# A change to a kernel

A Trainium2 kernel in Tile for eight cores. Each change is traced through the code before it is run; then its result is given, and at the end why.

## The inputs

From the reference program:

~~~python
kernel_name = 'mk_prb_d2_jaxref_r8_9daaf6'
~~~

The reference program's inputs, by name, type and shape, before any split over the cores:

~~~text
L0_attn_encodings: bfloat16 [8, 512, 128]
L0_attn_attn_w: bfloat16 [384, 128]
L0_attn_attn_b: bfloat16 [384]
L0_attn_out_w: bfloat16 [128, 128]
L0_attn_out_b: bfloat16 [128]
L0_ffn_w_fc: bfloat16 [512, 128]
L0_ffn_b_fc: bfloat16 [512]
L0_ffn_w_proj: bfloat16 [128, 512]
L0_ffn_b_proj: bfloat16 [128]
L1_attn_Wq: bfloat16 [128, 128]
L1_attn_Wkv: bfloat16 [256, 128]
L1_attn_Wo: bfloat16 [128, 128]
L1_ffn_Wg: bfloat16 [8, 128, 512]
L1_ffn_Wu: bfloat16 [8, 128, 512]
L1_ffn_Wd: bfloat16 [8, 512, 128]
~~~

## The kernel

This version passes the check below. Lines that stand in the diff are not repeated here, as marked.

~~~python
import ml_dtypes
import numpy as np
import concourse.tile as tile
from concourse import mybir
F32 = mybir.dt.float32
BF16 = mybir.dt.bfloat16
I32 = mybir.dt.int32
AF = mybir.ActivationFunctionType
ALU = mybir.AluOpType
AX = mybir.AxisListType
P = 128
T = 4
H = 16
NE = 8
FT = 4
SCALE = 8.0 ** -0.5
LN_EPS = 1e-5
# ... lines 18 to 23 stand in the diff
    ident = np.eye(P, dtype=np.float32)
    p = np.arange(P)
    mask = np.zeros((P, 4, P), np.float32)
    for j in range(4):
        mask[(p // 8) % 4 == j, j, :] = 1.0
    return np.concatenate([ident, mask.reshape(P, 4 * P)], axis=1).astype(ml_dtypes.bfloat16)
def kernel(tc, ins, outs):
    nc = tc.nc
    out = outs[0]
    x_in = ins["L0_attn_encodings"]
    cst_d = nc.inline_tensor(_consts(), name="kconsts")
    import contextlib
# ... lines 36 to 71 stand in the diff
        nc.sync.dma_start(out=w1[:, 3, :], in_=ins["L1_attn_Wo"][:, :])
# ... lines 73 to 290 stand in the diff
~~~

## The check

Each version is built for the chip and then run in the instruction-level simulator with its race detector on. The run must end, and the outputs must be finite and agree with the reference within bounds. A version can fail by a data race, a semaphore race, a deadlock, NaN or inf, wrong values, a read of memory that it has not written, or a refusal by the build. The simulator fills memory that was never written with NaN and refuses most reads of bytes that still belong to an earlier tile. Tile gives a tile its slot at its first write; tiles of one tag take their slots in the order in which the code first writes them, while other ready work may be reordered; a deadlock over slots is found when the kernel is built.

## Change 1, to the kernel above

~~~diff
--- before.py
+++ after.py
@@ -18,6 +18,7 @@
 DEN_EPS = 1e-8
 EXP_SET = "natural_log_exp_and_others"
 GROUP = [list(range(8))]
+MB = 3
 def input_shard_spec():
     return {"L0_attn_encodings": (("core_a", "core_b", "hbm"), None, None)}
 def _consts():
@@ -36,36 +37,33 @@
     with contextlib.ExitStack() as ctx:
         cp = ctx.enter_context(tc.sbuf_pool(name="cp", bufs=1))
         wk = ctx.enter_context(tc.sbuf_pool(name="wk", bufs=2))
-        pp = ctx.enter_context(tc.sbuf_pool(name="pp", bufs=6))
+        pp = ctx.enter_context(tc.sbuf_pool(name="pp", bufs=7))
         ps_s = ctx.enter_context(tc.psum_pool(name="ps_s", bufs=2))
         ps_v = ctx.enter_context(tc.psum_pool(name="ps_v", bufs=1))
-        ps_a = ctx.enter_context(tc.psum_pool(name="ps_a", bufs=1))
-        ps_m = ctx.enter_context(tc.psum_pool(name="ps_m", bufs=2))
+        ps_m = ctx.enter_context(tc.psum_pool(name="ps_m", bufs=MB))
+        ctx.enter_context(tc.manual_schedule())
         def ct(name, shape, dt=BF16):
             return cp.tile(shape, dt, name=name)
         xb = ct("xb", [P, T, P])
         nc.sync.dma_start(out=xb[:], in_=x_in[0].rearrange("(t p) d -> p t d", p=P))
+        w0 = ct("w0", [P, 4, P])
+        nc.sync.dma_start(out=w0[:, 0:3, :], in_=ins["L0_attn_attn_w"].rearrange("(c p) i -> p c i", p=P))
         cst = ct("cst", [P, 5 * P])
         nc.sync.dma_start(out=cst[:], in_=cst_d[:, :])
         ident = cst[:, 0:P]
-        maskrep = cst[:, P:]
-        w0 = ct("w0", [P, 4, P])
-        aw = ins["L0_attn_attn_w"].rearrange("(h c d) i -> c h d i", h=H, c=3)
-        for c in range(3):
-            nc.sync.dma_start(out=w0[:, c, :], in_=aw[c])
-        nc.sync.dma_start(out=w0[:, 3, :], in_=ins["L0_attn_out_w"][:, :])
-        ab = ct("ab", [P, 3])
-        abv = ins["L0_attn_attn_b"].rearrange("(h c d) -> c h d", h=H, c=3)
-        for c in range(3):
-            nc.sync.dma_start(out=ab[:, c : c + 1], in_=abv[c])
+        mask3 = cst[:, P:].rearrange("p (j q) -> p j q", j=4)
+        brow = ct("brow", [1, 9 * P])
+        def row(name):
+            return ins[name].rearrange("(o n) -> o n", o=1)
+        nc.sync.dma_start(out=brow[:, 0 : 3 * P], in_=row("L0_attn_attn_b"))
         wfc = ct("wfc", [P, T, P])
         nc.sync.dma_start(out=wfc[:], in_=ins["L0_ffn_w_fc"].rearrange("(t p) d -> p t d", p=P))
+        nc.sync.dma_start(out=brow[:, 3 * P : 7 * P], in_=row("L0_ffn_b_fc"))
         wpj = ct("wpj", [P, 4 * P])
         nc.sync.dma_start(out=wpj[:], in_=ins["L0_ffn_w_proj"][:, :])
-        brow = ct("brow", [1, 6 * P])
-        nc.sync.dma_start(out=brow[:, 0 : 4 * P], in_=ins["L0_ffn_b_fc"].rearrange("(o n) -> o n", o=1))
-        nc.sync.dma_start(out=brow[:, 4 * P : 5 * P], in_=ins["L0_ffn_b_proj"].rearrange("(o n) -> o n", o=1))
-        nc.sync.dma_start(out=brow[:, 5 * P :], in_=ins["L0_attn_out_b"].rearrange("(o n) -> o n", o=1))
+        nc.sync.dma_start(out=w0[:, 3, :], in_=ins["L0_attn_out_w"][:, :])
+        nc.sync.dma_start(out=brow[:, 7 * P : 8 * P], in_=row("L0_ffn_b_proj"))
+        nc.sync.dma_start(out=brow[:, 8 * P :], in_=row("L0_attn_out_b"))
         w1 = ct("w1", [P, 4, P])
         nc.sync.dma_start(out=w1[:, 0, :], in_=ins["L1_attn_Wq"][:, :])
         nc.sync.dma_start(out=w1[:, 1:3, :], in_=ins["L1_attn_Wkv"].rearrange("(c p) d -> p c d", p=P))
@@ -73,218 +71,485 @@
         wg = ct("wg", [P, NE, FT * P])
         wu = ct("wu", [P, NE, FT * P])
         wd = ct("wd", [P, NE, FT, P])
-        nc.gpsimd.dma_start(out=wg[:], in_=ins["L1_ffn_Wg"].rearrange("e d f -> d e f"))
-        nc.gpsimd.dma_start(out=wu[:], in_=ins["L1_ffn_Wu"].rearrange("e d f -> d e f"))
-        nc.gpsimd.dma_start(out=wd[:], in_=ins["L1_ffn_Wd"].rearrange("e (p c) d -> p e c d", c=FT))
+        nc.sync.dma_start(out=wu[:], in_=ins["L1_ffn_Wu"].rearrange("e d f -> d e f"))
+        nc.sync.dma_start(out=wg[:], in_=ins["L1_ffn_Wg"].rearrange("e d f -> d e f"))
+        nc.sync.dma_start(out=wd[:], in_=ins["L1_ffn_Wd"].rearrange("e (p c) d -> p e c d", c=FT))
         nc.scalar.preload_act_table_set(EXP_SET)
         epst = ct("epst", [P, 1], F32)
         nc.vector.memset(epst[:], LN_EPS)
-        ones = ct("ones", [P, P])
+        ones = ct("ones", [P, 4 * P])
         nc.vector.memset(ones[:], 1.0)
-        def transpose4(dst, srcs, eng):
-            n = len(srcs)
-            pt = ps_m.tile([P, 2 * 512], BF16, name="pt", tag="m")
+        one1 = ones[0:1, 0:P]
+        held = [0]
+        def mtile(name, dt=F32):
+            held[0] += 1
+            assert held[0] <= MB, name
+            return ps_m.tile([P, 512 if dt == F32 else 1024], dt, name=name, tag="m")
+        def mfree():
+            held[0] -= 1
+        def room(k=1):
+            return held[0] + k <= MB
+        bg = []
+        def add(prio, gen):
+            bg.append([prio, len(bg), gen])
+            bg.sort(key=lambda g: (g[0], g[1]))
+        def slot(width=3):
+            for g in list(bg[:width]):
+                try:
+                    next(g[2])
+                except StopIteration:
+                    bg.remove(g)
+        def drain(pred):
+            n = 0
+            while not pred():
+                slot(4)
+                n += 1
+                assert n < 2000
+        done = set()
+        def transposes(pt, srcs):
             for i, s in enumerate(srcs):
                 nc.tensor.transpose(pt[:, i * P : (i + 1) * P], s, ident)
-            if eng == "act":
-                nc.scalar.copy(dst, pt[:, 0 : n * P])
-            else:
-                nc.vector.tensor_copy(dst, pt[:, 0 : n * P])
         def quant_scale(src3, nb, nm):
-            am = wk.tile([P, nb], F32, name=f"am_{nm}", tag="am")
+            am = wk.tile([P, nb], F32, name=f"am_{nm}", tag="am", bufs=4)
             nc.vector.tensor_reduce(am[:], src3, axis=AX.X, op=ALU.max, apply_absolute_value=True)
+            yield
             nc.vector.tensor_scalar(am[:], am[:], 2.0**-126, None, op0=ALU.max)
             ai = am[:].bitcast(I32)
+            yield
             nc.vector.tensor_scalar(ai, ai, 0x7F800000, None, op0=ALU.bitwise_and)
-            mg = wk.tile([P, nb], F32, name=f"mg_{nm}", tag="mg")
+            yield
+            mg = wk.tile([P, nb], F32, name=f"mg_{nm}", tag="mg", bufs=4)
             nc.vector.tensor_scalar(mg[:], am[:], 1.5 * 2.0**20, None, op0=ALU.mult)
+            yield
             return mg
-        def quant(dst3, src3, nb, nm, eng):
-            mg = quant_scale(src3, nb, nm)
+        def quant(dst3, src3, nb, nm, e1, e2):
+            mg = yield from quant_scale(src3, nb, nm)
             mb = mg[:].unsqueeze(2).broadcast_to([P, nb, 32])
-            tmp = wk.tile([P, nb, 32], F32, name=f"qt_{nm}", tag="qt")
-            eng.tensor_tensor(tmp[:], src3, mb, op=ALU.add)
-            eng.tensor_tensor(dst3, tmp[:], mb, op=ALU.subtract)
+            tmp = wk.tile([P, nb, 32], F32, name=f"qt_{nm}", tag="qt", bufs=4)
+            e1.tensor_tensor(tmp[:], src3, mb, op=ALU.add)
+            yield
+            e2.tensor_tensor(dst3, tmp[:], mb, op=ALU.subtract)
+            yield
         def b32(ap):
             return ap.rearrange("p (b k) -> p b k", k=32)
-        def ln_stats(srcs, nm):
-            n = len(srcs)
-            mv = wk.tile([P, n, 2], F32, name=f"mv_{nm}", tag="mv")
-            for i, s in enumerate(srcs):
-                st = wk.tile([P, 6], F32, name=f"st_{nm}{i}", tag="st")
-                nc.vector.bn_stats(st[:], s)
-                nc.vector.bn_aggr(mv[:, i, :], st[:])
-            rs = wk.tile([P, n], F32, name=f"rs_{nm}", tag="rs")
-            nc.scalar.activation(rs[:], mv[:, :, 1], AF.Ln, bias=epst[:])
-            nc.scalar.activation(rs[:], rs[:], AF.Exp, scale=-0.5)
-            return mv, rs
-        mv0, rs0 = ln_stats([xb[:, t, :] for t in range(T)], "l0")
-        xn = ct("xn", [P, T, P], F32)
-        xnb = ct("xnb", [P, T, P])
-        for t in range(T):
-            nc.vector.tensor_scalar(xn[:, t, :], xb[:, t, :], mv0[:, t, 0:1], rs0[:, t : t + 1], op0=ALU.subtract, op1=ALU.mult)
-        nc.vector.tensor_copy(xnb[:], xn[:])
+        def flat(t3):
+            return t3[:].rearrange("p c d -> p (c d)")
+        def bn(src, mv, nm):
+            st = wk.tile([P, 6], F32, name=f"st_{nm}", tag="st", bufs=4)
+            nc.vector.bn_stats(st[:], src)
+            nc.vector.bn_aggr(mv, st[:])
         w0T = ct("w0T", [P, 4, P])
-        transpose4(w0T[:].rearrange("p c d -> p (c d)"), [w0[:, c, :] for c in range(4)], "act")
-        wfq = ct("wfq", [P, T, P])
-        quant(b32(wfq[:].rearrange("p t d -> p (t d)")), b32(wfc[:].rearrange("p t d -> p (t d)")), 16, "wf", nc.gpsimd)
-        wpq = ct("wpq", [P, 4 * P])
-        quant(b32(wpq[:]), b32(wpj[:]), 16, "wp", nc.gpsimd)
-        wfT = ct("wfT", [P, T * P])
-        transpose4(wfT[:], [wfq[:, c, :] for c in range(4)], "act")
-        wpT = ct("wpT", [P, 4, P])
-        transpose4(wpT[:].rearrange("p c d -> p (c d)"), [wpq[:, c * P : (c + 1) * P] for c in range(4)], "act")
         w1T = ct("w1T", [P, 4, P])
-        transpose4(w1T[:].rearrange("p c d -> p (c d)"), [w1[:, c, :] for c in range(4)], "act")
+        wTs = [w0T, w1T]
         xnT = [ct(f"xnT{l}", [P, T * P]) for l in range(2)]
-        transpose4(xnT[0][:], [xnb[:, t, :] for t in range(T)], "dve")
         kT = [ct(f"kT{l}", [P, T * P]) for l in range(2)]
         qm = [ct(f"qm{l}", [P, T, 4 * P]) for l in range(2)]
         va = [ct(f"va{l}", [P, T, H * 9]) for l in range(2)]
         for l in range(2):
             nc.gpsimd.memset(va[l][:], 1.0)
-        def qkv(l, t0, nt, wT):
-            n = nt * P
-            sl = slice(t0 * P, t0 * P + n)
-            pk = ps_m.tile([P, 512], F32, name=f"pk{l}_{t0}", tag="m")
-            nc.tensor.matmul(pk[:, 0:n], wT[:, 1, :], xnT[l][:, sl], start=True, stop=True)
+        xn = ct("xn", [P, T, P], F32)
+        xnb = ct("xnb", [P, T, P])
+        xq = ct("xq", [P, T * P])
+        xqT = ct("xqT", [P, T * P])
+        wfq = ct("wfq", [P, T, P])
+        wfT = ct("wfT", [P, T * P])
+        wpq = ct("wpq", [P, 4 * P])
+        wpT = ct("wpT", [P, 4, P])
+        hg = ct("hg", [P, T, 512], F32)
+        xres = ct("xres", [P, T, P], F32)
+        x1 = ct("x1", [P, T, P], F32)
+        y1 = ct("y1", [P, T, P], F32)
+        rec = ct("rec", [P, 2, T, H], F32)
+        qb = brow[0:1, 0 : 3 * P].rearrange("o (h c d) -> o c h d", h=H, c=3)
+        def mm_k(l, t, n):
+            pk = mtile(f"pk{l}_{t}")
+            sl = slice(t * P, (t + n) * P)
             if l == 0:
-                nc.vector.tensor_scalar(kT[l][:, sl], pk[:, 0:n], ab[:, 1:2], None, op0=ALU.add)
-            else:
-                nc.vector.tensor_copy(kT[l][:, sl], pk[:, 0:n])
-            pq = ps_m.tile([P, 512], F32, name=f"pq{l}_{t0}", tag="m")
-            nc.tensor.matmul(pq[:, 0:n], wT[:, 0, :], xnT[l][:, sl], start=True, stop=True)
-            for t in range(nt):
-                pqb = pq[:, t * P : (t + 1) * P].unsqueeze(1).broadcast_to([P, 4, P])
-                mk = maskrep.rearrange("p (j q) -> p j q", j=4)
-                o = qm[l][:, t0 + t, :].rearrange("p (j q) -> p j q", j=4)
+                nc.tensor.matmul(pk[:, 0 : n * P], bq2[0:1, P : 2 * P], ones[0:1, 0 : n * P], start=True, stop=False)
+            nc.tensor.matmul(pk[:, 0 : n * P], wTs[l][:, 1, :], xnT[l][:, sl], start=l == 1, stop=True)
+            return pk
+        def mm_q(l, t, n):
+            pq = mtile(f"pq{l}_{t}")
+            sl = slice(t * P, (t + n) * P)
+            if l == 0:
+                nc.tensor.matmul(pq[:, 0 : n * P], bq2[0:1, 0:P], ones[0:1, 0 : n * P], start=True, stop=False)
+            nc.tensor.matmul(pq[:, 0 : n * P], wTs[l][:, 0, :], xnT[l][:, sl], start=l == 1, stop=True)
+            return pq
+        def mm_v(l, t, n):
+            pv = mtile(f"pvv{l}_{t}")
+            for i in range(n):
+                o = pv[:, i * P : (i + 1) * P]
                 if l == 0:
-                    nc.vector.scalar_tensor_tensor(o, pqb, ab[:, 0:1], mk, op0=ALU.add, op1=ALU.mult)
-                else:
-                    nc.vector.tensor_tensor(o, pqb, mk, op=ALU.mult)
-            pv = ps_m.tile([P, 512], F32, name=f"pvv{l}_{t0}", tag="m")
-            for t in range(nt):
-                nc.tensor.matmul(pv[:, t * P : (t + 1) * P], xnT[l][:, (t0 + t) * P : (t0 + t + 1) * P], wT[:, 2, :], start=True, stop=True)
-            o = va[l][:, t0 : t0 + nt, :].rearrange("p t (h e) -> p (t h) e", e=9)[:, :, 0:8]
-            nc.vector.tensor_copy(o, pv[:, 0:n].rearrange("p (th e) -> p th e", e=8))
-        qkv(0, 0, T, w0T)
-        xq = ct("xq", [P, T * P])
-        quant(b32(xq[:]), b32(xn[:].rearrange("p t d -> p (t d)")), 16, "xq", nc.vector)
-        xqT = ct("xqT", [P, T * P])
-        transpose4(xqT[:], [xq[:, t * P : (t + 1) * P] for t in range(T)], "dve")
-        hg = ct("hg", [P, T, 512], F32)
-        for t in range(T):
-            pf = ps_m.tile([P, 512], F32, name=f"pf{t}", tag="m")
-            nc.tensor.matmul(pf[:], xqT[:, t * P : (t + 1) * P], wfT[:], start=True, stop=False)
-            nc.tensor.matmul(pf[:], ones[0:1, :], brow[0:1, 0 : 4 * P], start=False, stop=True)
-            nc.scalar.activation(hg[:, t, :], pf[:], AF.Gelu)
-        bvr = ct("bvr", [P, P])
-        nc.vector.tensor_scalar(bvr[:], ones[:], ab[:, 2:3], None, op0=ALU.mult)
-        pb = ps_m.tile([P, 512], F32, name="pb", tag="m")
-        nc.tensor.matmul(pb[:, 0:P], bvr[:], w0T[:, 3, :], start=True, stop=False)
-        nc.tensor.matmul(pb[:, 0:P], ones[0:1, :], brow[0:1, 4 * P : 5 * P], start=False, stop=False)
-        nc.tensor.matmul(pb[:, 0:P], ones[0:1, :], brow[0:1, 5 * P :], start=False, stop=True)
-        bbc = ct("bbc", [P, P], F32)
-        nc.vector.tensor_copy(bbc[:], pb[:, 0:P])
-        xres = ct("xres", [P, T, P], F32)
-        for t in range(T):
-            nc.gpsimd.tensor_tensor(xres[:, t, :], xb[:, t, :], bbc[:], op=ALU.add)
-        def ffn_back(t):
+                    nc.tensor.matmul(o, one1, bq2[0:1, 2 * P :], start=True, stop=False)
+                nc.tensor.matmul(o, xnT[l][:, (t + i) * P : (t + i + 1) * P], wTs[l][:, 2, :], start=l == 1, stop=True)
+            return pv
+        def ev_k(l, t, n, pk, eng):
+            dst = kT[l][:, t * P : (t + n) * P]
+            eng(dst, pk[:, 0 : n * P])
+            mfree()
+        def ev_q(l, t, pq, i):
+            pqb = pq[:, i * P : (i + 1) * P].unsqueeze(1).broadcast_to([P, 4, P])
+            nc.vector.tensor_tensor(qm[l][:, t + i, :].rearrange("p (j q) -> p j q", j=4), pqb, mask3, op=ALU.mult)
+        def ev_v(l, t, n, pv, eng):
+            o = va[l][:, t : t + n, :].rearrange("p t (h e) -> p (t h) e", e=9)[:, :, 0:8]
+            eng(o, pv[:, 0 : n * P].rearrange("p (th e) -> p th e", e=8))
+            mfree()
+        dve_copy = nc.vector.tensor_copy
+        act_copy = nc.scalar.copy
+        bq2 = ct("bq2", [1, 3 * P])
+        mv0 = ct("mv0", [P, T, 2], F32)
+        rs0 = ct("rs0", [P, T], F32)
+        nc.gpsimd.tensor_copy(bq2[:].rearrange("o (c h d) -> o c h d", c=3, h=H), qb)
+        pw = mtile("pw0", BF16)
+        transposes(pw, [w0[:, c, :] for c in range(3)])
+        bn(xb[:, 0, :], mv0[:, 0, :], "x0")
+        nc.scalar.activation(rs0[:, 0:1], mv0[:, 0:1, 1], AF.Ln, bias=epst[:])
+        nc.scalar.activation(rs0[:, 0:1], rs0[:, 0:1], AF.Exp, scale=-0.5)
+        for t in range(1, T):
+            bn(xb[:, t, :], mv0[:, t, :], f"x{t}")
+        nc.scalar.activation(rs0[:, 1:], mv0[:, 1:, 1], AF.Ln, bias=epst[:])
+        nc.scalar.activation(rs0[:, 1:], rs0[:, 1:], AF.Exp, scale=-0.5)
+        nc.scalar.copy(w0T[:, 0:3, :].rearrange("p c (h d) -> p c h d", h=H), pw[:, 0 : 3 * P].rearrange("p (h c d) -> p c h d", h=H, c=3))
+        mfree()
+        def ln0(dst, t):
+            nc.vector.tensor_scalar(dst[:, t, :], xb[:, t, :], mv0[:, t, 0:1], rs0[:, t : t + 1], op0=ALU.subtract, op1=ALU.mult)
+        ln0(xnb, 0)
+        px = mtile("px0", BF16)
+        transposes(px, [xnb[:, 0, :]])
+        act_copy(xnT[0][:, 0:P], px[:, 0:P])
+        mfree()
+        ln0(xnb, 1)
+        q0, k0 = mm_q(0, 0, 1), mm_k(0, 0, 1)
+        ev_q(0, 0, q0, 0)
+        mfree()
+        ev_k(0, 0, 1, k0, act_copy)
+        v0 = mm_v(0, 0, 1)
+        ev_v(0, 0, 1, v0, act_copy)
+        def g_qkv0(t, n):
+            for i in range(n):
+                if t + i > 1:
+                    ln0(xnb, t + i)
+            yield
+            while not room():
+                yield
+            px = mtile(f"px{t}", BF16)
+            transposes(px, [xnb[:, t + i, :] for i in range(n)])
+            yield
+            dve_copy(xnT[0][:, t * P : (t + n) * P], px[:, 0 : n * P])
+            mfree()
+            yield
+            while not room(2):
+                yield
+            pq, pk = mm_q(0, t, n), mm_k(0, t, n)
+            yield
+            for i in range(n):
+                ev_q(0, t, pq, i)
+                yield
+            mfree()
+            ev_k(0, t, n, pk, dve_copy)
+            done.add(("qk0", t))
+            yield
+            while not room():
+                yield
+            pv = mm_v(0, t, n)
+            yield
+            ev_v(0, t, n, pv, dve_copy)
+            for i in range(n):
+                done.add(("qkv0", t + i))
+        def g_xq():
+            for t in range(T):
+                ln0(xn, t)
+                yield
+            yield from quant(b32(xq[:]), b32(flat(xn)), 16, "xq", nc.vector, nc.vector)
+            while not room():
+                yield
+            px = mtile("pxq", BF16)
+            transposes(px, [xq[:, t * P : (t + 1) * P] for t in range(T)])
+            yield
+            dve_copy(xqT[:], px[:, 0 : 4 * P])
+            mfree()
+            done.add("xq")
+        def g_wf():
+            yield from quant(b32(flat(wfq)), b32(flat(wfc)), 16, "wf", nc.gpsimd, nc.gpsimd)
+            yield
+            while not room():
+                yield
+            px = mtile("pwf", BF16)
+            transposes(px, [wfq[:, c, :] for c in range(4)])
+            yield
+            dve_copy(wfT[:], px[:, 0 : 4 * P])
+            mfree()
+            done.add("wf")
+        def g_res():
+            while not room():
+                yield
+            pb = mtile("pb")
+            nc.tensor.matmul(pb[:, 0:P], one1, brow[0:1, 7 * P : 8 * P], start=True, stop=False)
+            nc.tensor.matmul(pb[:, 0:P], one1, brow[0:1, 8 * P :], start=False, stop=True)
+            yield
+            bbc = ct("bbc", [P, P], F32)
+            dve_copy(bbc[:], pb[:, 0:P])
+            mfree()
+            yield
+            for t in range(T):
+                nc.gpsimd.tensor_tensor(xres[:, t, :], xb[:, t, :], bbc[:], op=ALU.add)
+                yield
+            done.add("res")
+        def g_wT(src, dst, key):
+            while not room():
+                yield
+            px = mtile(f"p{key}", BF16)
+            transposes(px, src)
+            yield
+            dve_copy(dst, px[:, 0 : len(src) * P])
+            mfree()
+            done.add(key)
+        def g_wp():
+            yield from quant(b32(wpq[:]), b32(wpj[:]), 16, "wp", nc.gpsimd, nc.gpsimd)
+            yield
+            yield from g_wT([wpq[:, c * P : (c + 1) * P] for c in range(4)], flat(wpT), "wp")
+        def g_ffn(t):
             hq = wk.tile([P, 512], BF16, name=f"hq{t}", tag="hq")
-            quant(b32(hq[:]), b32(hg[:, t, :]), 16, f"h{t}", nc.vector)
+            yield from quant(b32(hq[:]), b32(hg[:, t, :]), 16, f"h{t}", nc.vector, nc.vector)
+            while not (room() and "wp" in done and "res" in done):
+                yield
+            px = mtile(f"phT{t}", BF16)
+            transposes(px, [hq[:, c * P : (c + 1) * P] for c in range(4)])
+            yield
             hT = wk.tile([P, 512], BF16, name=f"hT{t}", tag="hT")
-            transpose4(hT[:], [hq[:, c * P : (c + 1) * P] for c in range(4)], "dve")
-            pj = ps_m.tile([P, 512], F32, name=f"pj{t}", tag="m")
+            dve_copy(hT[:], px[:, 0 : 4 * P])
+            mfree()
+            yield
+            while not room():
+                yield
+            pj = mtile(f"pj{t}")
             for c in range(4):
                 nc.tensor.matmul(pj[:, 0:P], hT[:, c * P : (c + 1) * P], wpT[:, c, :], start=(c == 0), stop=(c == 3))
+            yield
             nc.vector.tensor_tensor(xres[:, t, :], pj[:, 0:P], xres[:, t, :], op=ALU.add)
-        den = ct("den", [P, 2, T, H], F32)
-        rec = ct("rec", [P, 2, T, H], F32)
-        def attention(l, t):
-            pv = ps_v.tile([P, 512], F32, name=f"pv{l}_{t}", tag="pv")
-            order = [t] + list(range(t))
-            first = True
-            for n, kt in enumerate(order):
-                for u in range(2):
-                    sc = ps_s.tile([P, 2, 512], F32, name=f"sc{l}_{t}_{kt}_{u}", tag="sc")
-                    for ii in range(2):
-                        r = slice(32 * (2 * u + ii), 32 * (2 * u + ii) + 32)
-                        nc.tensor.matmul(sc[:, ii, :], kT[l][r, kt * P : (kt + 1) * P], qm[l][r, t, :], start=True, stop=True)
-                    pe = pp.tile([P, 2, 512], BF16, name=f"pe{l}_{t}_{kt}_{u}", tag="pe")
-                    nc.scalar.activation(pe[:], sc[:], AF.Exp, scale=SCALE)
-                    if kt == t:
-                        pe3 = pe[:].rearrange("p a (j q) -> p (a j) q", q=P)
-                        nc.gpsimd.affine_select(pe3, pe3, pattern=[[0, 8], [1, P]], compare_op=ALU.is_ge, fill=0.0, base=0, channel_multiplier=-1)
-                    for ii in range(2):
-                        for j in range(4):
-                            h = 4 * (2 * u + ii) + j
-                            last = n == len(order) - 1 and h == H - 1
-                            nc.tensor.matmul(pv[:, h * 9 : h * 9 + 9], pe[:, ii, j * P : (j + 1) * P], va[l][:, kt, h * 9 : h * 9 + 9], start=first, stop=last, skip_group_check=True)
-                            first = False
+            mfree()
+            done.add(("ffn", t))
+        pvt = {}
+        def norm(l, t):
+            pv = pvt.pop((l, t))
             p9 = pv[:, 0 : H * 9].rearrange("p (h e) -> p h e", e=9)
-            dsl, rsl = den[:, l, t, :], rec[:, l, t, :]
-            nc.vector.tensor_copy(dsl, p9[:, :, 8])
+            rsl = rec[:, l, t, :]
             if l == 1:
-                nc.vector.scalar_tensor_tensor(dsl, dsl, DEN_EPS, dsl, op0=ALU.mult, op1=ALU.add)
-            nc.vector.reciprocal(rsl, dsl)
+                dsl = wk.tile([P, H], F32, name=f"den{t}", tag="den")
+                nc.vector.tensor_copy(dsl[:], p9[:, :, 8])
+                nc.vector.scalar_tensor_tensor(dsl[:], dsl[:], DEN_EPS, dsl[:], op0=ALU.mult, op1=ALU.add)
+                nc.vector.reciprocal(rsl, dsl[:])
+            else:
+                nc.vector.reciprocal(rsl, p9[:, :, 8])
             o = wk.tile([P, P], BF16, name=f"ao{l}_{t}", tag="ao")
             nc.vector.tensor_tensor(o[:].rearrange("p (h e) -> p h e", e=8), p9[:, :, 0:8], rsl.unsqueeze(2).broadcast_to([P, H, 8]), op=ALU.mult)
+            return o
+        def g_chain(l, t, o):
+            while not room():
+                yield
+            px = mtile(f"poT{l}{t}", BF16)
+            transposes(px, [o[:]])
+            yield
             oT = wk.tile([P, P], BF16, name=f"aoT{l}_{t}", tag="aoT")
-            transpose4(oT[:], [o[:]], "dve")
-            return oT
-        nc.scalar.preload_act_table_set(EXP_SET)
-        x1 = ct("x1", [P, T, P], F32)
-        def mid(t):
-            oT = attention(0, t)
-            pa = ps_a.tile([P, 512], F32, name=f"pa0_{t}", tag="pa")
-            nc.tensor.matmul(pa[:, 0:P], oT[:], w0T[:, 3, :], start=True, stop=True)
+            dve_copy(oT[:], px[:, 0:P])
+            mfree()
+            yield
+            while not (room() and ("ow" if l == 0 else "w1") in done and (l == 1 or ("ffn", t) in done)):
+                yield
+            pa = mtile(f"pa{l}{t}")
+            nc.tensor.matmul(pa[:, 0:P], oT[:], wTs[l][:, 3, :], start=True, stop=True)
+            yield
+            if l == 1:
+                nc.vector.tensor_tensor(y1[:, t, :], pa[:, 0:P], x1[:, t, :], op=ALU.add)
+                mfree()
+                done.add(("y1", t))
+                return
             nc.vector.tensor_tensor(x1[:, t, :], pa[:, 0:P], xres[:, t, :], op=ALU.add)
-            mv, rs = ln_stats([x1[:, t, :]], f"l1_{t}")
+            mfree()
+            mv = wk.tile([P, 2], F32, name=f"mv1_{t}", tag="mv1")
+            bn(x1[:, t, :], mv[:], f"y{t}")
+            yield
+            rs = wk.tile([P, 1], F32, name=f"rs1_{t}", tag="rs1")
+            nc.scalar.activation(rs[:], mv[:, 1:2], AF.Ln, bias=epst[:])
+            yield
+            nc.scalar.activation(rs[:], rs[:], AF.Exp, scale=-0.5)
+            yield
             xn1 = wk.tile([P, P], BF16, name=f"xn1_{t}", tag="xn1")
-            nc.vector.tensor_scalar(xn1[:], x1[:, t, :], mv[:, 0, 0:1], rs[:, 0:1], op0=ALU.subtract, op1=ALU.mult)
-            transpose4(xnT[1][:, t * P : (t + 1) * P], [xn1[:]], "dve")
-            qkv(1, t, 1, w1T)
-        for t in range(T):
-            ffn_back(t)
-            mid(t)
-        y1 = ct("y1", [P, T, P], F32)
-        for t in range(T):
-            oT = attention(1, t)
-            pa = ps_a.tile([P, 512], F32, name=f"pa1_{t}", tag="pa")
-            nc.tensor.matmul(pa[:, 0:P], oT[:], w1T[:, 3, :], start=True, stop=True)
-            nc.vector.tensor_tensor(y1[:, t, :], pa[:, 0:P], x1[:, t, :], op=ALU.add)
+            nc.vector.tensor_scalar(xn1[:], x1[:, t, :], mv[:, 0:1], rs[:], op0=ALU.subtract, op1=ALU.mult)
+            yield
+            while not (room() and "w1" in done):
+                yield
+            px = mtile(f"px1{t}", BF16)
+            transposes(px, [xn1[:]])
+            yield
+            dve_copy(xnT[1][:, t * P : (t + 1) * P], px[:, 0:P])
+            mfree()
+            done.add(("xn1T", t))
+            yield
+            while not room(2):
+                yield
+            pq, pk = mm_q(1, t, 1), mm_k(1, t, 1)
+            yield
+            ev_q(1, t, pq, 0)
+            mfree()
+            ev_k(1, t, 1, pk, dve_copy)
+            done.add(("qk1", t))
+            yield
+            while not room():
+                yield
+            pv = mm_v(1, t, 1)
+            yield
+            ev_v(1, t, 1, pv, dve_copy)
+            done.add(("qkv1", t))
+            for u in PRE:
+                add(30 + t, g_upre(t, u))
+        upre = {}
+        PRE = (1, 3)
+        def mm_gate(dst, w, e, t):
+            we = w[:, e, :].rearrange("p (f c) -> p c f", c=FT)
+            xt = xnT[1][:, t * P : (t + 1) * P]
+            for c in range(FT):
+                nc.tensor.matmul(dst[:, c * P : (c + 1) * P], we[:, c, :], xt, start=True, stop=True)
+        def g_upre(t, u):
+            up = ct(f"upre{t}_{u}", [P, 2, 512])
+            for ii in range(2):
+                while not room():
+                    yield
+                pu = mtile(f"pu{t}_{u}_{ii}")
+                mm_gate(pu, wu, 2 * u + ii, t)
+                yield
+                dve_copy(up[:, ii, :], pu[:])
+                mfree()
+                yield
+            upre[(t, u)] = up
+        units = []
+        for l in range(2):
+            for t in range(T):
+                for n, kt in enumerate([t] + list(range(t))):
+                    for u in range(2):
+                        units.append((l, t, kt, u))
+        def qk(unit):
+            l, t, kt, u = unit
+            drain(lambda: (l, t) == (0, 0) or (f"qk{l}", t) in done or (f"qkv{l}", t) in done)
+            sc = ps_s.tile([P, 2, 512], F32, name=f"sc{l}_{t}_{kt}_{u}", tag="sc")
+            for ii in range(2):
+                r = slice(32 * (2 * u + ii), 32 * (2 * u + ii) + 32)
+                nc.tensor.matmul(sc[:, ii, :], kT[l][r, kt * P : (kt + 1) * P], qm[l][r, t, :], start=True, stop=True)
+            return sc
+        left = {}
+        for un in units:
+            left[un[:2]] = left.get(un[:2], 0) + 1
+        def pv_mm(unit, pe):
+            l, t, kt, u = unit
+            drain(lambda: (l, t) == (0, 0) or (f"qkv{l}", t) in done)
+            first = (l, t) not in pvt
+            if first:
+                pvt[(l, t)] = ps_v.tile([P, 512], F32, name=f"pv{l}_{t}", tag="pv")
+            pv = pvt[(l, t)]
+            left[(l, t)] -= 1
+            for ii in range(2):
+                for j in range(4):
+                    h = 4 * (2 * u + ii) + j
+                    nc.tensor.matmul(pv[:, h * 9 : h * 9 + 9], pe[:, ii, j * P : (j + 1) * P], va[l][:, kt, h * 9 : h * 9 + 9], start=first, stop=left[(l, t)] == 0 and ii == 1 and j == 3, skip_group_check=True)
+                    first = False
+            if left[(l, t)] == 0:
+                o = norm(l, t)
+                add(t if l == 0 else 20 + t, g_chain(l, t, o))
+        add(10, g_qkv0(1, 1))
+        add(11, g_xq())
+        add(12, g_wf())
+        add(13, g_qkv0(2, 2))
+        add(14, g_wT([w0[:, 3, :]], w0T[:, 3, :], "ow"))
+        add(15, g_wp())
+        add(15, g_res())
+        add(16, g_wT([w1[:, c, :] for c in range(4)], flat(w1T), "w1"))
+        def gelu_phase():
+            drain(lambda: "xq" in done and "wf" in done and held[0] == 0)
+            for t in range(T):
+                pf = ps_m.tile([P, 512], F32, name=f"pf{t}", tag="m")
+                nc.tensor.matmul(pf[:], one1, brow[0:1, 3 * P : 7 * P], start=True, stop=False)
+                nc.tensor.matmul(pf[:], xqT[:, t * P : (t + 1) * P], wfT[:], start=False, stop=True)
+                nc.scalar.activation(hg[:, t, :], pf[:], AF.Gelu)
+                add(17, g_ffn(t))
+            nc.scalar.preload_act_table_set(EXP_SET)
+        pend = []
+        nxt = qk(units[0])
+        for n, un in enumerate(units):
+            if un == (0, 2, 2, 0):
+                gelu_phase()
+            sc = nxt
+            if n + 1 < len(units):
+                nxt = qk(units[n + 1])
+            l, t, kt, u = un
+            pe = pp.tile([P, 2, 512], BF16, name=f"pe{l}_{t}_{kt}_{u}", tag="pe")
+            nc.scalar.activation(pe[:], sc[:], AF.Exp, scale=SCALE)
+            age = 1
+            if kt == t:
+                pe3 = pe[:].rearrange("p a (j q) -> p (a j) q", q=P)
+                nc.gpsimd.affine_select(pe3, pe3, pattern=[[0, 8], [1, P]], compare_op=ALU.is_ge, fill=0.0, base=0, channel_multiplier=-1)
+                age = 3
+            slot()
+            pend.append((n + age, un, pe))
+            for p in [p for p in pend if p[0] <= n]:
+                pend.remove(p)
+                pv_mm(p[1], p[2])
+            slot()
         every = [ct(f"ev{t}", [P, 8, P]) for t in range(T)]
         outv = out.rearrange("r (t p) d -> t p r d", p=P)
-        def moe(t):
-            py = ps_a.tile([P, 512], F32, name=f"py{t}", tag="pa")
-            xt = xnT[1][:, t * P : (t + 1) * P]
-            for u in range(NE // 2):
-                gp = ps_s.tile([P, 2, 512], F32, name=f"gp{t}_{u}", tag="sc")
-                ups = []
+        munits = [(t, u) for t in range(T) for u in range(NE // 2)]
+        def gate(unit):
+            t, u = unit
+            drain(lambda: ("xn1T", t) in done)
+            gp = ps_s.tile([P, 2, 512], F32, name=f"gp{t}_{u}", tag="sc")
+            for ii in range(2):
+                mm_gate(gp[:, ii, :], wg, 2 * u + ii, t)
+            return gp
+        pys = {}
+        def down(unit, hh):
+            t, u = unit
+            if t not in pys:
+                pys[t] = ps_v.tile([P, 512], F32, name=f"py{t}", tag="pv")
+            py = pys[t]
+            for ii in range(2):
+                e = 2 * u + ii
+                for c in range(FT):
+                    nc.tensor.matmul(py[:, 0:P], hh[:, ii, c * P : (c + 1) * P], wd[:, e, c, :], start=(e == 0 and c == 0), stop=(e == NE - 1 and c == FT - 1))
+            if u == NE // 2 - 1:
+                drain(lambda: ("y1", t) in done)
+                ob = wk.tile([P, P], BF16, name=f"ob{t}", tag="ob", bufs=4)
+                nc.vector.tensor_tensor(ob[:], py[:, 0:P], y1[:, t, :], op=ALU.add)
+                with tc.collective(replica_groups=GROUP, shared_outs=[every[t][:]], sems=1) as cc:
+                    (recv,) = cc.sems
+                    cc.remote_dma_broadcast_einops(every[t][:], ob[:], remote_sem=recv, repeat="R p f -> S p R f")
+                    cc.wait_inc(recv, 16, acquire=[every[t][:]])
+                nc.sync.dma_start(out=outv[t], in_=every[t][:])
+        for p in list(pend):
+            slot()
+            pv_mm(p[1], p[2])
+        nxt = gate(munits[0])
+        prev = None
+        for n, un in enumerate(munits):
+            t, u = un
+            gp = nxt
+            sg = wk.tile([P, 2, 512], BF16, name=f"sg{t}_{u}", tag="sg", bufs=3)
+            nc.scalar.activation(sg[:], gp[:], AF.Silu)
+            if n + 1 < len(munits):
+                nxt = gate(munits[n + 1])
+            slot()
+            hh = wk.tile([P, 2, 512], BF16, name=f"hh{t}_{u}", tag="hh", bufs=3)
+            if u in PRE:
+                drain(lambda: (t, u) in upre)
+                nc.vector.tensor_tensor(flat(hh), flat(sg), flat(upre[(t, u)]), op=ALU.mult)
+            else:
                 for ii in range(2):
-                    e = 2 * u + ii
-                    wge = wg[:, e, :].rearrange("p (f c) -> p c f", c=FT)
-                    for c in range(FT):
-                        nc.tensor.matmul(gp[:, ii, c * P : (c + 1) * P], wge[:, c, :], xt, start=True, stop=True)
-                sg = wk.tile([P, 2, 512], BF16, name=f"sg{t}_{u}", tag="sg", bufs=3)
-                nc.scalar.activation(sg[:], gp[:], AF.Silu)
-                for ii in range(2):
-                    e = 2 * u + ii
-                    wue = wu[:, e, :].rearrange("p (f c) -> p c f", c=FT)
-                    up = ps_m.tile([P, 512], F32, name=f"up{t}_{e}", tag="m")
-                    for c in range(FT):
-                        nc.tensor.matmul(up[:, c * P : (c + 1) * P], wue[:, c, :], xt, start=True, stop=True)
-                    hh = wk.tile([P, 512], BF16, name=f"hh{t}_{e}", tag="hh", bufs=3)
-                    nc.vector.tensor_tensor(hh[:], sg[:, ii, :], up[:], op=ALU.mult)
-                    for c in range(FT):
-                        nc.tensor.matmul(py[:, 0:P], hh[:, c * P : (c + 1) * P], wd[:, e, c, :], start=(e == 0 and c == 0), stop=(e == NE - 1 and c == FT - 1))
-            ob = wk.tile([P, P], BF16, name=f"ob{t}", tag="ob", bufs=4)
-            nc.vector.tensor_tensor(ob[:], py[:, 0:P], y1[:, t, :], op=ALU.add)
-            return ob
-        for t in range(T):
-            ob = moe(t)
-            with tc.collective(replica_groups=GROUP, shared_outs=[every[t][:]], sems=1) as cc:
-                (recv,) = cc.sems
-                cc.remote_dma_broadcast_einops(every[t][:], ob[:], remote_sem=recv, repeat="R p f -> S p R f")
-                cc.wait_inc(recv, 16, acquire=[every[t][:]])
-            nc.sync.dma_start(out=outv[t], in_=every[t][:])
+                    drain(lambda: room())
+                    up = mtile(f"up{t}_{u}_{ii}")
+                    mm_gate(up, wu, 2 * u + ii, t)
+                    nc.vector.tensor_tensor(hh[:, ii, :], sg[:, ii, :], up[:], op=ALU.mult)
+                    mfree()
+            if prev is not None:
+                down(*prev)
+            slot()
+            prev = (un, hh)
+        down(*prev)
+        assert not bg, bg
~~~

### Trace

1. The diff in order.
 - `MB = 3` is new.
 - `pp` goes from 6 to 7 slots, `ps_a` goes away, `ps_m` gets `MB` banks, and `tc.manual_schedule()` is entered.
 - Loads of `w0`, `brow` (now `[1, 9*P]`) and `cst` are reordered. The q/k/v split moves from the DMA to the copies. The expert weights move to the sync queue.
 - `ones` widens to `[P, 4*P]`.
 - `mtile`/`mfree`/`room` count tag `m`. `bg`, `add`, `slot`, `drain` and `done` interleave generators at trace time.
 - `am`, `mg`, `qt`, `st` get `bufs=4`. `hq`, `hT`, `ao`, `aoT`, `xn1`, `den`, `mv1`, `rs1` keep the pool's 2.
 - QKV, FFN, norm, chain, attention units and MoE are rewritten. `py` moves to tag `pv`.

2. PSUM space. `ps_s` takes 2 slots of `[P, 2, 512]` F32, 4 banks. `ps_v` takes 1 and `ps_m` takes 3. The sum is 8, exactly the 8 banks the Trainium skill gives. A BF16 tile of 1024 elements is 2048 bytes, one bank. Legal.

3. Is the bias add legal? `bq2` is written by `nc.gpsimd.tensor_copy`, SBUF to SBUF, before the first `mm_q`. `mm_k` for l = 0 opens with `start=True, stop=False` and closes with `start=l == 1`, which is False. For l = 1 the single matmul starts. In `mm_v` each 128-column group opens and closes before the next begins, so clearing the bank's bits loses no open sum. The values hold.

4. Head permutation. Weight row `(h, c, d)` becomes column `(h c d)` of `pw` after the transpose, and the scalar copy rearranges it to `p c h d`. `qb` views `(h c d)` as `o c h d` and `bq2` is written in the same order. They agree.

5. `pv` groups. Only the first matmul of (l, t) carries `start`. The bits of the rest of the bank are then clear, and each 9-column head overwrites first and adds later. Units of one t may arrive diagonal-late, but the sum does not care. The last use sets `left` to 0 and calls `norm`. Sound.

6. Tag `m`: can more than 3 be live? Every `mtile` asserts `held <= MB`. `gelu_phase` bypasses it, but first drains to `held[0] == 0`, and each `pf` has its reader directly after its write. That tag is guarded. The 2-slot tags in `wk` have no such counter, so their live ranges need a trace.

7. Tag `aoT`, held from `dve_copy(oT[:], px[:, 0:P])` to the matmul into `pa`. That matmul stands behind `while not (room() and ... ("ffn", t) in done)` for l = 0. So `aoT0_0` stays live until ffn 0 is done. The question is whether `aoT0_1` and `aoT0_2` are written before that. The slots are run by hand; s counts `slot` calls.
 - n = 0: s1, s2 advance qkv0(1), xq, wf.
 - n = 1: `qk(units[2])` drains until `("qk0", 1)`, s3 to s6 with width 4; qkv0(2,2) reaches its q/k matmuls. s7, s8 finish qkv0(1).
 - n = 2: wf finishes, and "ow" starts (s9, s10).
 - n = 3: xq finds no room once, then gets it; "ow" finishes. wp step 1 (s11, s12).
 - n = 4: xq and qkv0(2,2) finish. Unit 1 (age 3) arrives, `left[(0,0)]` reaches 0, and chain(0,0) is added with priority 0 (s13, s14).
 - n = 5: s15 writes `aoT0_0`. s16 finds ffn 0 not done and polls.
 - n = 6: `gelu_phase` passes its drain at once and adds four `g_ffn` at priority 17. Units 3 and 5 complete t = 1, so chain(0,1) joins with priority 1 and takes its `px` in s18.
 - n = 7: s19 writes `aoT0_1`. Both slots of tag `aoT` are now taken. wp finishes in s20.

8. From here chain(0,0) and chain(0,1) occupy two of the three window places in every `slot()`, and only one other generator moves. `res` finishes in s23 (n = 9) and w1 takes s24 and s25. g_ffn(0) gets its first step in s26 (n = 10), then s27, s28 (n = 11) and s29 (n = 12). These four are the `am` reduce, max, and, and the `mg` multiply. `hq0` is still unwritten.

9. At n = 12, unit 11 comes due (11 + 1). It is the last of t = 2: units 6, 8 left at n = 9, units 7, 9 at n = 10, and unit 10 at n = 11. `norm(0, 2)` runs and chain(0,2) is added with priority 2. The window of three is now chain 0, chain 1, chain 2. s30 gives chain(0,2) its transpose with held = 1, and s31 (n = 13) emits `dve_copy(oT[:], px[:, 0:P])` for `aoT0_2`. That is the third live tile of a two-slot tag.

10. Could this merely be a long wait that something later satisfies? The copy needs the slot of `aoT0_0`, released by the matmul into `pa00`. That matmul is emitted after `("ffn", 0)`, hence after `transposes(px, [hq[...]])` and the `pj0` matmuls on the TensorE queue. Those need `hq0`, written by two VectorE instructions (`tmp` add, `hq` subtract). g_ffn(0) next moves only in a `drain` of width 4, the one for `qk(units[20])` at n = 19, long after s31. So VectorE order is: copy into `aoT0_2`, then the `hq0` writes. TensorE order is: transpose of `hq0`, then `pa00`. VectorE waits for `pa00`, and `pa00` stands behind a transpose that waits for VectorE. The Trainium skill's queue rules (VectorE strict FIFO, matmuls in program order) leave no way past. The cycle closes.

11. Could the order be changed to break it? If work were freely reordered, the `hq0` chain could be hoisted above the copy. `tc.manual_schedule()` is entered for the whole kernel, and the whole generator machinery only makes sense if emitted order is kept. The printed lines do not define the call, which leaves the one doubt. The margin on the counts is wide: g_ffn(0) lacks about seven further steps when the third `aoT` is written, so an off-by-one in step 7 changes nothing.

12. Remaining places. `hq`: with the chains crowding the window, the ffns run nearly alone. `am`/`mg`/`qt` have 4 slots for few live users. `pe`: at most about four pending for 7 slots. The `py` groups use `pv` one t at a time, with `ob` reading before the next. `upre` tiles are each unique, 8 at 2 KiB, small beside the 208 KiB. The expert-weight loads move to the sync queue.

13. Weighing: the numbers and the PSUM budget hold. The one fault is the slot cycle on tag `aoT`, certain if program order is kept and met at build time before any data is computed. The forecast is a deadlock over slots, with the doubt resting on how strictly the manual schedule holds order.

Verdict before the run: it deadlocks (chance of passing: 17 in 100).

### Result

The version deadlocked.

~~~text
concourse.bass_interp.DeadlockException: Deadlock detected!
Tile aoT0_2_538 (needed by I-539, InstTensorCopy from kernel.py::354) is waiting for a slot of tag 'aoT' of pool 'wk' (bufs=2); all of that tag's slots are held by aoT0_0_351, aoT0_1_429.
If the tiles on a line above must be live at the same time, raise bufs= for their tag or give some of them another tag.
Core 0, ins I-615, InstTensorTensor from kernel.py::129 deadlocked waiting for instruction I-539, InstTensorCopy from kernel.py::354 to start in instruction I-615
Core 0, ins I-616, InstTensorTensor from kernel.py::131 deadlocked waiting for instruction I-615, InstTensorTensor from kernel.py::129 to complete in instruction I-616
Core 0, ins I-618, InstMatmult from kernel.py::111 deadlocked waiting for instruction I-616, InstTensorTensor from kernel.py::131 to complete in instruction I-618
Core 0, ins I-619, InstMatmult from kernel.py::111 deadlocked waiting for instruction I-616, InstTensorTensor from kernel.py::131 to complete in instruction I-619
Core 0, ins I-619, InstMatmult from kernel.py::111 deadlocked waiting for instruction I-618, InstMatmult from kernel.py::111 to start in instruction I-619
Core 0, ins I-620, InstMatmult from kernel.py::111 deadlocked waiting for instruction I-619, InstMatmult from kernel.py::111 to start in instruction I-620
Core 0, ins I-621, InstMatmult from kernel.py::111 deadlocked waiting for instruction I-619, InstMatmu
~~~

## Trying a fix

Steps 9 and 10 found it: `aoT0_2_538`, wanted by copy I-539, finds `aoT0_0_351` and `aoT0_1_429` holding both slots, and the quantisation I-615, I-616 and transposes I-618 on stand behind it. One slot per token tile is needed, likewise for the other tiles kept across a `yield`.

~~~diff
--- before.py
+++ after.py
@@ -310,5 +310,5 @@
             yield from g_wT([wpq[:, c * P : (c + 1) * P] for c in range(4)], flat(wpT), "wp")
         def g_ffn(t):
-            hq = wk.tile([P, 512], BF16, name=f"hq{t}", tag="hq")
+            hq = wk.tile([P, 512], BF16, name=f"hq{t}", tag="hq", bufs=4)
             yield from quant(b32(hq[:]), b32(hg[:, t, :]), 16, f"h{t}", nc.vector, nc.vector)
             while not (room() and "wp" in done and "res" in done):
@@ -317,5 +317,5 @@
             transposes(px, [hq[:, c * P : (c + 1) * P] for c in range(4)])
             yield
-            hT = wk.tile([P, 512], BF16, name=f"hT{t}", tag="hT")
+            hT = wk.tile([P, 512], BF16, name=f"hT{t}", tag="hT", bufs=4)
             dve_copy(hT[:], px[:, 0 : 4 * P])
             mfree()
@@ -342,5 +342,5 @@
             else:
                 nc.vector.reciprocal(rsl, p9[:, :, 8])
-            o = wk.tile([P, P], BF16, name=f"ao{l}_{t}", tag="ao")
+            o = wk.tile([P, P], BF16, name=f"ao{l}_{t}", tag="ao", bufs=4)
             nc.vector.tensor_tensor(o[:].rearrange("p (h e) -> p h e", e=8), p9[:, :, 0:8], rsl.unsqueeze(2).broadcast_to([P, H, 8]), op=ALU.mult)
             return o
@@ -351,5 +351,5 @@
             transposes(px, [o[:]])
             yield
-            oT = wk.tile([P, P], BF16, name=f"aoT{l}_{t}", tag="aoT")
+            oT = wk.tile([P, P], BF16, name=f"aoT{l}_{t}", tag="aoT", bufs=4)
             dve_copy(oT[:], px[:, 0:P])
             mfree()
@@ -367,13 +367,13 @@
             nc.vector.tensor_tensor(x1[:, t, :], pa[:, 0:P], xres[:, t, :], op=ALU.add)
             mfree()
-            mv = wk.tile([P, 2], F32, name=f"mv1_{t}", tag="mv1")
+            mv = wk.tile([P, 2], F32, name=f"mv1_{t}", tag="mv1", bufs=4)
             bn(x1[:, t, :], mv[:], f"y{t}")
             yield
-            rs = wk.tile([P, 1], F32, name=f"rs1_{t}", tag="rs1")
+            rs = wk.tile([P, 1], F32, name=f"rs1_{t}", tag="rs1", bufs=4)
             nc.scalar.activation(rs[:], mv[:, 1:2], AF.Ln, bias=epst[:])
             yield
             nc.scalar.activation(rs[:], rs[:], AF.Exp, scale=-0.5)
             yield
-            xn1 = wk.tile([P, P], BF16, name=f"xn1_{t}", tag="xn1")
+            xn1 = wk.tile([P, P], BF16, name=f"xn1_{t}", tag="xn1", bufs=4)
             nc.vector.tensor_scalar(xn1[:], x1[:, t, :], mv[:, 0:1], rs[:], op0=ALU.subtract, op1=ALU.mult)
             yield
~~~

Layer 0 has four `aoT` tiles, and chain(1, t) starts only after chain(0, t) has used its own, so four slots always suffice. The other widened tags hold at most four live tiles for the same reason. The added space is a few KiB per partition in roughly 150 of 208. PSUM and the emitted order stay. The remaining risk is a numerical or race fault that the deadlock hid. Chance of passing: 86 in 100.

The patched version passed the check.

The run confirms that the slot cycle is gone and that the deadlock hid no second fault that the check can find; no chip ran the patched version. It cures the fault for the check, gives up no part of the change, and keeps the emitted order.

"One slot per token tile is needed" is false for `aoT`: chain(0,0) frees its tile in the drain at n = 19, before chain(0,3) exists, so three suffice. "For the same reason" is false of `hq`, `hT`, `mv1`, `rs1` and `xn1`, which have only four tiles each. No run tested their hunks alone.

## Why change 1 failed

The rule that a tile waits for a free slot of its tag comes from the message. That wait closes into a cycle only because VectorE keeps the emitted order, which the message gives. The printed message breaks off before it reaches the matmul into `pa00`; that this matmul stands behind the transposes of `hq0` is read from the code.

In the earlier kernel `ffn_back(t)` came before `mid(t)`, and the `pa` matmul directly followed `attention`. Each `aoT` tile was thus consumed in its own trip, and the pool's two slots sufficed.

On a chip. The build stops while the instructions are being ordered, so no program exists and nothing reaches a chip.

The trace in hindsight. The forecast was right, by the real cause. Steps 7 to 10 decided it; the counts s1 to s31 recount correctly.

Step 10 says `hq0` is "written by two VectorE instructions"; only the subtract writes it, the add writes `tmp`. Step 11 says ffn 0 "lacks about seven further steps"; after the `mg` step six remain: add, subtract, transposes, `hT` copy, `pj` matmuls, final add. Neither changes the cycle.

The doubt of step 11, whether `manual_schedule()` keeps the emitted order, rested on a call that the printed lines do not define. The result settles it for the pair that decides: the `tmp` add waits for the third `aoT` copy to start. Step 12's view of `hq` was not counted out. The patched version gives that tag four slots, so its run does not test whether two would have been enough.

To carry over. When a hand-interleaved schedule lets several generators hold a tile while they poll a condition, count the tiles of each tag live at once against its slots, and check whether the work that meets the condition is issued behind the next write of that tag.
